# A change to a kernel

A Trainium2 kernel in raw Bass. Each change is traced through the code before it is run; then its result is given, and at the end why.

## The inputs

From the reference program:

~~~python
kernel_name = 'mk_flamingo_gated_d2_seqx_r4_42fb79'
~~~

The reference program's inputs, by name, type and shape:

~~~text
x: float32 [32, 128, 256]
ctx_1024: float32 [32, 128, 256]
fside_BxS2_0: float32 [32, 128]
g_xattn: float32 [2]
g_ffn: float32 [2]
L0_xattn_w_q: float32 [256, 256]
L0_xattn_b_q: float32 [256]
L0_xattn_w_k: float32 [256, 256]
L0_xattn_b_k: float32 [256]
L0_xattn_w_v: float32 [256, 256]
L0_xattn_b_v: float32 [256]
L0_xattn_w_o: float32 [256, 256]
L0_xattn_b_o: float32 [256]
L0_ffn_gamma: float32 [256]
L0_ffn_beta: float32 [256]
L0_ffn_Wg: float32 [8, 256]
L0_ffn_bg: float32 [8]
L0_ffn_W1: float32 [8, 1024, 256]
L0_ffn_b1: float32 [8, 1024]
L0_ffn_W2: float32 [8, 256, 1024]
L0_ffn_b2: float32 [8, 256]
L1_xattn_Wq: float32 [256, 256]
L1_xattn_Wk: float32 [256, 256]
L1_xattn_Wv: float32 [256, 256]
L1_xattn_Wo: float32 [256, 256]
L1_ffn_slot_query: float32 [1, 16, 256]
L1_ffn_d_Wq: float32 [256, 256]
L1_ffn_d_Wk: float32 [256, 256]
L1_ffn_d_Wv: float32 [256, 256]
L1_ffn_d_Wo: float32 [256, 256]
L1_ffn_d_bq: float32 [256]
L1_ffn_d_bk: float32 [256]
L1_ffn_d_bv: float32 [256]
L1_ffn_d_bo: float32 [256]
L1_ffn_c_Wq: float32 [256, 256]
L1_ffn_c_Wk: float32 [256, 256]
L1_ffn_c_Wv: float32 [256, 256]
L1_ffn_c_Wo: float32 [256, 256]
L1_ffn_c_bq: float32 [256]
L1_ffn_c_bk: float32 [256]
L1_ffn_c_bv: float32 [256]
L1_ffn_c_bo: float32 [256]
L1_ffn_e_ln_g: float32 [16, 256]
L1_ffn_e_ln_b: float32 [16, 256]
L1_ffn_e_W1: float32 [16, 256, 1024]
L1_ffn_e_b1: float32 [16, 1024]
L1_ffn_e_Wg: float32 [16, 256, 1024]
L1_ffn_e_bg: float32 [16, 1024]
L1_ffn_e_W2: float32 [16, 1024, 256]
L1_ffn_e_b2: float32 [16, 256]
~~~

## The kernel

This version passes the check below. Parts that the changes do not touch are left out, as marked.

~~~python
import itertools
from contextlib import ExitStack
import numpy as np
import concourse.bass as bass
from concourse import mybir
ALU = mybir.AluOpType
ACT = mybir.ActivationFunctionType
AX = mybir.AxisListType.X
F32 = mybir.dt.float32
I32 = mybir.dt.int32
U32 = mybir.dt.uint32
F32R = mybir.dt.float32r
BF16 = mybir.dt.bfloat16
P = 128
B, D, H = 32, 256, 16
DH = D // H
C = D // P
HC = H // C
G = 4
E0, F0 = 8, 1024
E1, F1, NS = 16, 1024, 16
# ... lines 22 to 28 stand in the diff
DUMP = E0 * ROWS_EACH
ARENA = 33776
# ... lines 31 to 37 stand in the diff
class Track:
    def __init__(self, sem, steps, items, base=0):
        self.sem, self.steps, self.items, self.base = sem, steps, items, base
    def at(self, item, step):
        if isinstance(item, int):
            item = min(item, self.items - 1)
        return item * len(self.steps) + (self.steps.index(step) + 1 + self.base)
def build(nc, a, out):
    ctx = ExitStack()
    with ctx:
        def sb(name, shape, dt=F32):
            return ctx.enter_context(nc.sbuf_tensor(name, shape, dt))
        def sem(name):
            return ctx.enter_context(nc.semaphore(name))
# ... lines 52 to 54 left out
        w_sb = sb("w_sb", [P, len(WEIGHTS), C, D])
# ... lines 56 to 60 left out
        gates = sb("gates", [P, 4])
        tg = sb("tg", [P, 4])
        qcol = sb("qcol", [P, 3, C])
# ... lines 64 to 68 left out
        bvm = sb("bvm", [P, C, 2])
        pick = sb("pick", [P, 4, P], BF16)
        ident_b = sb("ident_b", [P, P], BF16)
# ... lines 72 to 77 stand in the diff
        slot_f = sb("slot_f", [P, 2, B])
        slot_i = sb("slot_i", [P, 2, B], I32)
        next_row = sb("next_row", [P, E0])
# ... lines 81 to 85 left out
        arena_at = nc.sbuf_base
        arena = sb("arena", [P, ARENA])
        cv = {}
        at = 0
# ... lines 90 to 94 left out
        col = {n: col_sb[:, i] for i, n in enumerate(COLS)}
        place = [0]
        def carve(*shape):
            n = int(np.prod(shape))
            v = arena[:, place[0]:place[0] + n]
            place[0] += n
            if len(shape) > 1:
                names = [f"d{i}" for i in range(len(shape))]
                v = v.rearrange(f"p ({' '.join(names)}) -> p {' '.join(names)}", **dict(zip(names[1:], shape[1:])))
            return v
        def rounded(name, first, *shape):
            return nc.alloc_sbuf_tensor_at(name, [P, *shape], F32R, offset=arena_at + 4 * first)
        ctxT = carve(2, C, P)
# ... lines 108 to 110 left out
        kbd = carve(3, C, 2, P)
        pT = carve(G, 4 * P)
        vz = carve(3, H, 2, DH)
# ... lines 114 to 119 left out
        m2 = nc.alloc_sbuf_tensor_at("m2", [P, G, 8, 4], BF16, offset=arena_at + 4 * place[0])
# ... lines 121 to 142 left out
        place[0] = max(place[0], 13568)
# ... lines 144 to 151 left out
        place[0] = ring_end
        route_at = place[0]
# ... lines 154 to 167 left out
        shift2 = carve(E0)
        nblk = carve(E0)
# ... lines 170 to 175 stand in the diff
        dst = carve(E0)
        ucmp = carve(UNITS, E0)
        uprod = carve(UNITS, E0)
# ... lines 179 to 183 left out
        place[0] = 0
# ... lines 185 to 194 left out
        assert place[0] <= attention_end, place[0]
        place[0] = max(attention_used, 12224)
# ... lines 197 to 206 stand in the diff
        sc = carve(C, P)
        pn = carve(C, P)
        pnT = carve(C, P)
        mk = carve(C, HC, NS)
        smx = carve(2)
# ... lines 212 to 225 stand in the diff
        hT = carve(C, 4, P)
        us = carve(F1)
        gs = carve(F1)
# ... lines 229 to 232 left out
        mv1 = carve(2)
        rs1 = carve(2)
# ... lines 235 to 250 stand in the diff
        cpT = carve(2, 2 * C, P)
        cout = carve(2, 2, D)
# ... lines 253 to 255 left out
        psS = ctx.enter_context(nc.psum_tensor("psS", [P, 2, 512], F32))
        psT = ctx.enter_context(nc.psum_tensor("psT", [P, 2, 512], F32))
        ps = [psS[:, 0, :], psS[:, 1, :], psT[:, 0, :], psT[:, 1, :]]
# ... lines 259 to 275 left out
        def pipeline(eng, body, first=-2, last=B + 4, steady=(4, B - 2)):
# ... lines 277 to 280 left out
                body(2 * j + 1, 1)
            for k in range(steady[1], last):
# ... lines 283 to 289 stand in the diff
        ld_ring_sw = [sem(f"ld_ring_sw{i}") for i in range(RING)]
        ring_ready, first_hi = sem("ring_ready"), sem("first_hi")
# ... lines 292 to 305 left out
        def attention(L):
# ... lines 307 to 309 left out
            ld_ctx = [sem(n + "ld_ctx0"), sem(n + "ld_ctx1")]
            pre_p = track(n + "pre_p", "K V xT Q")
            s_p = track(n + "s_p", "h0 h1")
# ... lines 313 to 318 left out
            m_a = track(n + "m_a", "mT")
# ... lines 320 to 322 left out
            out_v = track(n + "out_v", "den att x")
# ... lines 324 to 333 left out
            else:
# ... lines 335 to 341 left out
                x2_p = track(n + "x2_p", "pT av")
                x2_a = track(n + "x2_a", "pT")
# ... lines 344 to 355 stand in the diff
                        sp.dma_start(w_sb[:, 4:].rearrange("p n c d -> p (n c d)"), a["weights"][:, 4 * C * D:])\
                            .then_inc(ld_w, 16)
                    if not A and 0 <= k < EARLY_SETS:
                        sp.dma_start(set_at(k).rearrange("p e f -> p (e f)"), a["wset"][k]).then_inc(ld_set[k], 16)
                    if not A and k == EARLY_SETS:
                        sp.dma_start(dead[:, 0:12 * P], a["slots"]).then_inc(ld_slots, 16)
# ... lines 362 to 370 stand in the diff
                    if valid(k + 3) and k + 3 >= 2:
                        i = k + 3
                        before(sp, pre_p.sem, pre_p.at(k + 1, "V"))
                        sp.dma_start(ctxT[:, i % 2].rearrange("p c t -> p (c t)"), a["ctxT"][i]).then_inc(ld_ctx[i % 2], 16)
                if not A:
                    for s in st_x:
                        sp.wait_ge(s, 8 * B)
            def tensor(pe):
                def scores(k, h):
                    if valid(k):
                        if h == 0:
                            pe.wait_ge(pre_a.sem, pre_a.at(k, "Q"))
                            before(pe, mx_v.sem, mx_v.at(k - 1, "h1"))
                        else:
# ... lines 385 to 392 stand in the diff
                            pe.wait_ge(m_a.sem, m_a.at(k - 1, "mT"))
# ... lines 394 to 396 left out
                    for c in range(C):
                        if valid(k):
# ... lines 399 to 402 left out
                            if c == 1:
                                last.then_inc(s_p.sem, 1)
# ... lines 405 to 411 left out
                    if valid(k - 1):
                        for j in range(4):
                            for b in range(2):
                                p = slice(32 * (2 - 2 * h + b), 32 * (2 - 2 * h + b) + 32)
                                last = nc.tensor.matmul(psT[:, b, j * P:(j + 1) * P], pick[p, j, :], mT[p, :],
# ... lines 417 to 422 stand in the diff
                    scores(k, 0)
                    if valid(k - 2):
                        pe.wait_ge(av_a.sem, av_a.at(k - 2, "av"))
                        before(pe, out_v.sem, out_v.at(k - 3, "x"))
# ... lines 427 to 429 left out
                    if valid(k + 1):
                        pe.wait_ge(ld_ctx[(k + 1) % 2], dma_at(k + 1, (k + 1) % 2))
                        before(pe, m_a.sem, m_a.at(k - 1, "mT"))
                        before(pe, pre_a.sem, pre_a.at(k, "Q"))
# ... lines 434 to 437 left out
                        last.then_inc(pre_p.sem, 1)
# ... lines 439 to 441 left out
                        last.then_inc(pre_p.sem, 1)
# ... lines 443 to 473 left out
                        before(pe, rk_v.sem, rk_v.at(k - 4, "run") if valid(k - 4) else 0)
# ... lines 475 to 513 left out
                        before(pe, x2_a.sem, x2_a.at(k - 5, "pT"))
# ... lines 515 to 519 left out
                        pe.wait_ge(x2_a.sem, x2_a.at(k - 5, "pT"))
# ... lines 521 to 527 left out
                        before(pe, pre_a.sem, pre_a.at(k + 1, "Q"))
# ... lines 529 to 536 left out
                            before(pe, rk_v.sem, rk_v.at(k - 4, "run") if valid(k - 4) else 0)
# ... lines 538 to 545 left out
            def scalar(act):
                for k in steps:
# ... lines 548 to 584 left out
                        before(act, pre_p.sem, pre_p.at(k, "Q"))
                        nc.scalar.copy(xT.rearrange("p c t -> p (c t)"), ps[5][:, 0:D]).then_inc(pre_a.sem, 1)
                    if valid(k - 2):
                        act.wait_ge(o_p.sem, o_p.at(k - 2, "aT"))
                        before(act, o_p.sem, o_p.at(k - 3, "O"))
                        nc.scalar.copy(aT.rearrange("p c t -> p (c t)"), ps[7][:, 0:D]).then_inc(av_a.sem, 1)
                    if A and valid(k - 3):
                        act.wait_ge(rt_p.sem, rt_p.at(k - 3, "xnT"))
                        nc.scalar.copy(xnT.rearrange("p c t -> p (c t)"), ps[4][:, 0:D]).then_inc(rt_a.sem, 1)
                    if valid(k - 1):
                        act.wait_ge(st_p.sem, st_p.at(k - 1, "b"))
                        nc.scalar.activation(pT[:, 0:2, :], psT[:, :, :], ACT.Exp,
                                             bias=0.0 if A else fsT[:, k - 1:k]).then_inc(ex_a.sem, 1)
                    if not A and k == B + 4:
                        queries_out(act, 0, 6)
                    if not A and valid(k - 5):
                        act.wait_ge(x2_p.sem, x2_p.at(k - 5, "pT"))
                        before(act, x2_p.sem, x2_p.at(k - 6, "av"))
                        nc.scalar.copy(pnT.rearrange("p c t -> p (c t)"), ps[5][:, 0:D]).then_inc(x2_a.sem, 1)
                    if valid(k + 1):
                        act.wait_ge(pre_p.sem, pre_p.at(k + 1, "Q"))
# ... lines 606 to 610 left out
                    if valid(k):
                        act.wait_ge(m_p.sem, m_p.at(k, "mT"))
                        nc.scalar.copy(mT[:, :], ps[6][:, 0:P]).then_inc(m_a.sem, 1)
                    if not A and valid(k - 4):
                        act.wait_ge(x1_v.sem, x1_v.at(k - 4, "neg"))
                        before(act, x2_v.sem, x2_v.at(k - 5, "pn"))
                        for c in range(C):
# ... lines 618 to 624 stand in the diff
                        nc.vector.bn_stats(stat[:, 1, :], x_all[:, ln_i + 1]).then_inc(n2_v.sem, 1)
                    if A and valid(sl_i):
# ... lines 627 to 638 left out
                        nc.vector.scalar_tensor_tensor(out=rv, in0=cv["lnmul"], scalar=mv[:, 1, 1:2], in1=cv["lnadd"],
                                                       op0=ALU.mult, op1=ALU.add).then_inc(n2_v.sem, 1)
                    if not A and valid(sl_i):
                        dve.wait_ge(x1_a.sem, x1_a.at(sl_i, "e1"))
                        nc.vector.reciprocal(srz, sz).then_inc(x2_v.sem, 1)
                        dve.wait_ge(x2_v.sem, x2_v.at(sl_i, "rz"))
                        before(dve, x2_p.sem, x2_p.at(sl_i - 1, "pT"))
                        nc.vector.tensor_tensor(pn, sc, srz[:, :, None].to_broadcast([P, C, P]), ALU.mult)\
                            .then_inc(x2_v.sem, 1)
                    if valid(cur):
                        dve.wait_ge(s_p.sem, s_p.at(k, "h0"))
# ... lines 650 to 652 left out
                    if not A and valid(ln_i):
                        dve.wait_ge(out_v.sem, out_v.at(ln_i, "x"))
# ... lines 655 to 697 left out
                        dve.wait_ge(rk_v.sem, rk_v.at(sl_i, "run"))
# ... lines 699 to 712 left out
                        dve.wait_ge(s_p.sem, s_p.at(k, "h1"))
                        nc.vector.tensor_reduce(mx[:, 2:4, :], psS.rearrange("p b (j t) -> p b j t", j=4), AX, ALU.max,
                                                negate=True).then_inc(mx_v.sem, 1)
                        dve.wait_ge(mx_v.sem, mx_v.at(k, "h1"))
# ... lines 717 to 762 left out
                    if not A and valid(sl_i):
                        dve.wait_ge(x2_p.sem, x2_p.at(sl_i, "av"))
                        before(dve, x2_v.sem, x2_v.at(sl_i - 1, "sum"))
                        nc.vector.tensor_tensor(mk, ps[5][:, 0:D].rearrange("p (c h s) -> p c h s", c=C, h=HC),
                                                cv["mask8"][:, None, :, None].to_broadcast([P, C, HC, NS]),
                                                ALU.mult).then_inc(x2_v.sem, 1)
# ... lines 769 to 773 left out
                    if not A and valid(sl_i):
                        dve.wait_ge(x2_v.sem, x2_v.at(sl_i, "mask"))
                        nc.vector.tensor_reduce(oT_all[:, :, :, sl_i], mk.rearrange("p c h s -> p c s h"), AX,
                                                ALU.add).then_inc(x2_v.sem, 1)
# ... lines 778 to 784 left out
            def gpsimd(pool):
# ... lines 786 to 789 left out
                def gather(i):
                    before(pool, mix_v.sem, mix_v.at(i - 2, "y1"))
                    for c in range(2):
                        nc.gpsimd.indirect_dma_start(out=yg[:, i % 2, c, :], out_offset=None, in_=ys_dram[:, :],
                                                     in_offset=bass.IndirectOffsetOnAxis(
# ... lines 795 to 800 stand in the diff
                    if not A and valid(k + 3) and k >= -1:
                        gather(k + 3)
                    if A and valid(k - 3):
                        pool.wait_ge(n2_v.sem, n2_v.at(k - 3, "rv"))
                        before(pool, n2_v.sem, n2_v.at(k - 4, "shift"))
                        nc.gpsimd.tensor_tensor(rq, rv, mhalf[:, :].to_broadcast([P, 2]), ALU.pow).then_inc(n2_g.sem, 1)
# ... lines 807 to 839 left out
        def routing():
            def sync(sp):
                sp.wait_ge(a0_last["o"].sem, a0_last["o"].at(B - 1, "O"))
                sp.dma_start(b1_sb.rearrange("p e f -> p (e f)"), a["b1"].partition_broadcast(P)).then_inc(ld_b1, 16)
                sp.wait_ge(route_v.sem, route_v.at(0, "rows"))
                rows = nc.values_load_multi_w_load_instructions(next_i[0:1, 0:E0], engines=[sp.engine],
                                                                min_val=0, max_val=DUMP)[1]
                for e in range(E0):
                    sp.dma_start(xs_dram[bass.ds(rows[e], P), :], zero[:, :])\
                        .then_inc(tails, 16)
            def vector(dve):
# ... lines 851 to 854 left out
                dve.wait_ge(a0_last["run"].sem, a0_last["run"].at(B - 1, "run"))
# ... lines 856 to 883 left out
                tt(ex, top_val[:, :, :], top_val[:, :, 0, None].to_broadcast([P, B, E0]), ALU.subtract).then_inc(s, 1)
            def scalar(act):
                act.wait_ge(route_v.sem, route_v.at(0, "ex"))
                nc.scalar.activation(ex.rearrange("p b e -> p (b e)"), ex.rearrange("p b e -> p (b e)"), ACT.Exp)\
                    .then_inc(route_a, 1)
# ... lines 889 to 912 left out
                tt(wts[:, c, :], ex[:, :, c], rr2, ALU.mult)
# ... lines 914 to 919 stand in the diff
            x_a = track("m0_x_a", "hi off", UNITS)
            x_v = track("m0_x_v", "lo", UNITS)
            ge_a = track("m0_ge_a", "h0 h1", UNITS)
            tp_a = track("m0_tp_a", "a b", UNITS)
            b1_v = track("m0_b1_v", "h0 h1", UNITS)
# ... lines 925 to 931 left out
            def sync(sp):
                def first_row(j):
                    return sp.value_load(unit_s[0:1, j:j + 1], min_val=0, max_val=DUMP)
                def rows_in(j):
                    sp.dma_start(xs[:, j % 2, :], xs_dram[bass.ds(first_row(j), P), :]).then_inc(ld_xs[j % 2], 16)
                sp.wait_ge(route_v.sem, route_v.at(0, "unit_e"))
                for s in scat:
                    sp.wait_ge(s, 16 * B)
                sp.wait_ge(tails, 16 * E0)
                rows_in(0)
                rows_in(1)
                sp.dma_start(b2_sb.rearrange("p e d -> p (e d)"), a["b2"].partition_broadcast(P)).then_inc(ld_b2, 16)
                for j in range(UNITS + 1):
# ... lines 945 to 955 stand in the diff
                for e in range(RING, E0):
                    r = e % RING
                    units_done = pool.value_load(cend_i[0:1, e - RING:e - RING + 1], min_val=1, max_val=UNITS + 1)
# ... lines 959 to 1022 left out
            def scalar(act):
                for j in range(-1, UNITS + 1):
                    u = j % 2
                    if ok(j - 1):
                        for q, bank in ((0, 3), (1, 4)):
                            act.wait_ge(tp_p.sem, tp_p.at(j - 1, "ab"[q]))
                            before(act, dn_p.sem, dn_p.at(j - 2, "y") if j >= 2 else 0)
                            nc.scalar.copy(hT_hi[:, 4 * q:4 * q + 4, :], ps[bank][:, :]).then_inc(tp_a.sem, 1)
                    if ok(j):
                        for h in range(2):
                            act.wait_ge(b1_v.sem, b1_v.at(j, f"h{h}"))
                            v = hid[:, u, h * 512:(h + 1) * 512]
                            nc.scalar.activation(v, v, ACT.Gelu).then_inc(ge_a.sem, 1)
                    if ok(j + 1):
                        act.wait_ge(x_p.sem, x_p.at(j + 1, "x"))
                        before(act, up_p.sem, up_p.at(j - 1, "h1"))
                        for c in range(C):
                            last = nc.scalar.activation(xT_hi[:, 1 - u, c, :], ps[0][:, c * P:(c + 1) * P], ACT.Identity,
                                                        bias=col["beta"][:, c:c + 1], scale=col["gamma"][:, c:c + 1])
                        last.then_inc(x_a.sem, 1)
                        act.wait_ge(x_a.sem, x_a.at(j + 1, "hi"))
                        before(act, x_v.sem, x_v.at(j, "lo"))
                        for c in range(C):
                            last = nc.scalar.activation(xoff[:, c, :], xT_hi[:, 1 - u, c, :], ACT.Identity,
                                                        bias=nbeta[:, c:c + 1])
                        last.then_inc(x_a.sem, 1)
            def vector(dve):
# ... lines 1050 to 1055 stand in the diff
                    u = j % 2
                    if ok(j):
# ... lines 1058 to 1064 left out
                    if ok(j):
                        for h in range(2):
                            dve.wait_ge(up_p.sem, up_p.at(j, f"h{h}"))
                            before(dve, tp_p.sem, tp_p.at(j - 2, "ab"[h]))
                            nc.vector.tensor_tensor(hid[:, u, h * 512:(h + 1) * 512], ps[up_banks[u][h]][:, :],
                                                    b1_sb[:, bass.ds(es[j], 1), h * 512:(h + 1) * 512].rearrange("p o f -> p (o f)"),
                                                    ALU.add).then_inc(b1_v.sem, 1)
                    if ok(j + 1):
                        dve.wait_ge(x_a.sem, x_a.at(j + 1, "off"))
                        before(dve, up_p.sem, up_p.at(j - 1, "h1"))
                        for c in range(C):
                            last = nc.vector.scalar_tensor_tensor(out=xT_lo[:, 1 - u, c, :], in0=ps[0][:, c * P:(c + 1) * P],
# ... lines 1077 to 1082 stand in the diff
                            dve.wait_ge(ld_b2, 16)
                        before(dve, st_ys[1 - u], 16 * ((j - 1) // 2))
                        nc.vector.tensor_tensor(yb[:, 1 - u, :], ps[5][:, 0:D],
                                                b2_sb[:, bass.ds(es[j - 1], 1), :].rearrange("p o d -> p (o d)"), ALU.add)\
                            .then_inc(y_v.sem, 1)
# ... lines 1088 to 1144 stand in the diff
            T = E1 // 4
            FC = F1 // P
            pj = Track(e_p, ["o", "gb", "hT"], T)
# ... lines 1148 to 1152 left out
            kv_p, kv_a = track("m1_kv_p", "kv", T), track("m1_kv_a", "kv", T)
            ve2 = track("m1_v2", "m0 m1 tb y", T)
            m1_last.update(kv=kv_a, y=ve2)
# ... lines 1156 to 1162 stand in the diff
                for h in range(2):
                    sp.wait_ge(set_used, 5 * T - 1 + h)
                    b = slice(h * B // 2, (h + 1) * B // 2)
                    sp.dma_start(x_end[:, b], x_dram[b].rearrange("b p d -> p b d")).then_inc(ld_end[h], 16)
# ... lines 1167 to 1376 left out
        def combine():
            n = "c_"
            N = B // 2
            st_out = [sem(n + "st_out0"), sem(n + "st_out1")]
            s_p = track(n + "s_p", "s", N)
# ... lines 1382 to 1397 left out
            def sync(sp):
                for i in range(N):
                    sp.wait_ge(o_v.sem, o_v.at(i, "out"))
                    for b in range(2):
                        sp.dma_start(out[2 * i + b], cout[:, i % 2, b, :]).then_inc(st_out[i % 2], 16)
                for s in st_out:
                    sp.wait_ge(s, 16 * N)
# ... lines 1405 to 1431 left out
                        before(pe, t_a.sem, t_a.at(i - 2, "pT"))
# ... lines 1433 to 1442 left out
                        pe.wait_ge(t_a.sem, t_a.at(i - 1, "pT"))
# ... lines 1444 to 1451 left out
            def scalar(act):
                def values(q, half):
                    act.wait_ge(v_p.sem, v_p.at(q, "v"))
                    before(act, o_p.sem, o_p.at(2 * q - 3, "o"))
                    for j in (2 * half, 2 * half + 1):
                        nc.scalar.copy(cvo[:, q % 2, j].rearrange("p c d -> p (c d)"), ps[3 + j][:, :]).then_inc(v_a.sem, 1)
                values(0, 0)
                values(0, 1)
                for i in range(N + 1):
                    if ok(i - 1):
                        act.wait_ge(t_p.sem, t_p.at(i - 1, "pT"))
                        before(act, o_p.sem, o_p.at(i - 3, "o"))
                        nc.scalar.copy(cpT[:, (i - 1) % 2].rearrange("p c t -> p (c t)"), ps[2][:, :]).then_inc(t_a.sem, 1)
                    if ok(i):
                        act.wait_ge(s_v.sem, s_v.at(i, "sub"))
                        v = csc[:, i % 2].rearrange("p b d -> p (b d)")
                        nc.scalar.activation(v, v, ACT.Exp).then_inc(e_a.sem, 1)
                    if i % 2 == 1 and i < N - 1:
                        values((i + 1) // 2, 0)
                    if i % 2 == 0 and 2 <= i < N:
                        values(i // 2, 1)
            def vector(dve):
                for i in range(N + 2):
# ... lines 1475 to 1491 left out
                    if ok(i):
# ... lines 1493 to 1499 left out
                        before(dve, t_p.sem, t_p.at(i - 1, "pT"))
                        nc.vector.tensor_tensor(heads(cpn), heads(e), r[:, :, None].to_broadcast([P, 2 * H, NS]), ALU.mult)\
                            .then_inc(p_v.sem, 1)
            def gpsimd(pool):
                pool.wait_ge(m1_last["kv"].sem, m1_last["kv"].at(B // 8 - 1, "kv"))
                for i in range(N):
                    before(pool, s_p.sem, s_p.at(i - 2, "s"))
# ... lines 1507 to 1514 left out
        def setup():
            def sync(sp):
                sp.dma_start(x_all[:, 1], a["x"][0]).then_inc(ld_x[0], 16)
                sp.dma_start(x_all[:, 2], a["x"][1]).then_inc(ld_x[1], 16)
                for dst, src in ((const[:, :], a["const"]),
                                 (w_sb[:, 0:4].rearrange("p n c d -> p (n c d)"), a["weights"][:, 0:4 * C * D]),
                                 (col_sb[:, :, :].rearrange("p n c -> p (n c)"), a["cols"]),
                                 (wg_sb[:, :, :].rearrange("p c e -> p (c e)"), a["wg"]),
                                 (row_sb[:, :, :].rearrange("p n d -> p (n d)"), a["rows"].partition_broadcast(P)),
# ... lines 1524 to 1529 stand in the diff
                nc.vector.memset(zero[:, :], 0.0).then_inc(setup_v, 1)
# ... lines 1531 to 1548 left out
                    nc.vector.tensor_scalar(pick[:, j, :], ones[:, :], cv["pick"][:, j:j + 1], None, ALU.mult)
# ... lines 1550 to 1564 left out
            def tensor(pe):
                pe.wait_ge(setup_v, 3)
                pe.wait_ge(ld_const, 16 * 7)
                for c in range(C):
                    last = nc.tensor.matmul(ps[0][:, 0:D], pT[:, c, 0:P], w["o0"][:, c, :], start=c == 0, stop=c == C - 1)
                last.then_inc(setup_p, 1)
                for c in range(C):
                    last = nc.tensor.matmul(ps[1][:, 0:E0], pT[:, C + c, 0:P], wg_sb[:, c, :], start=c == 0, stop=c == C - 1)
                last.then_inc(setup_p, 1)
            def scalar(act):
                act.wait_ge(ld_const, 16 * 7)
                nc.scalar.activation(tg[:, :], gates[:, :], ACT.Tanh).then_inc(setup_a, 1)
            return sync, tensor, scalar, vector, None
        def run(*stages):
            with nc.Block() as block:
                of = [[s[n] for s in stages if s[n]] for n in range(5)]
                def chained(n):
                    def program(e):
                        for p in of[n]:
                            p(e)
                    return program
                if of[0]:
                    block.sync(chained(0))
                if of[1]:
                    block.tensor(chained(1))
                if of[2]:
                    block.scalar(chained(2))
                if of[3]:
                    block.vector(chained(3))
# ... lines 1594 to 1602 stand in the diff
        return m.reshape(-1, P, m.shape[-1]).transpose(1, 0, 2).reshape(P, -1)
# ... lines 1604 to 1613 left out
    const = np.concatenate([np.eye(P), t[:, None] < t[None, :], t[:, None] // DH == np.arange(HC),
                            np.broadcast_to(np.arange(E0), (P, E0)), np.broadcast_to(P * np.arange(B), (P, B)),
# ... lines 1616 to 1623 stand in the diff
    w12 = np.concatenate([
        f["L0_ffn_W1"].transpose(0, 2, 1).reshape(E0, C, P, F0).transpose(0, 2, 1, 3).reshape(E0, P, C * F0),
# ... lines 1626 to 1636 left out
    for t4 in range(E1 // 4):
        for m in (f[p + "e_W1"], f[p + "e_Wg"]):
            for c in range(C):
                sets.append(m[4 * t4:4 * t4 + 4, c * P:(c + 1) * P, :].transpose(1, 0, 2).reshape(P, -1))
# ... lines 1641 to 1652 stand in the diff
        "w12": w12, "b1": f["L0_ffn_b1"].reshape(1, -1), "b2": f["L0_ffn_b2"].reshape(1, -1),
    }
# ... lines 1655 to 1666 left out
~~~

## The check

Each version is built for the chip and then run in the instruction-level simulator with its race detector on. The run must end, and the outputs must be finite and agree with the reference within bounds. A version can fail by a data race, a semaphore race, a deadlock, NaN or inf, wrong values, a read of memory that it has not written, or a refusal by the build. The simulator fills memory that was never written with NaN and refuses most reads of bytes that still belong to an earlier tile.

## Change 1, to the kernel above

~~~diff
--- before.py
+++ after.py
@@ -22,7 +22,7 @@
 UNITS = 2 * B + E0 - 1
 RING = 2
 SETS = 6
-EARLY_SETS = 3
+EARLY_SETS = 4
 EARLY_PAIRS = 6
 TOKENS = B * P
 ROWS_EACH = TOKENS + P
@@ -31,7 +31,7 @@
 EPS = 1e-5
 QSCALE = 0.25
 CONSTS = {"ident": 128, "tri": 128, "mask8": 8, "iota8": 8, "thr": 32, "iotau": UNITS, "first": 8, "dsh": 8,
-          "parity": 2, "odd": 1, "pick": 4, "mask16": 16, "lnmul": 2, "lnadd": 2}
+          "parity": 2, "pick": 4, "part": 2, "mine": 8, "mask16": 16, "lnmul": 2, "lnadd": 2}
 WEIGHTS = ["q0", "k0", "v0", "o0", "q1", "k1", "v1", "o1", "dv", "do", "cq", "ck", "cv", "co"]
 ROWS = ["bo0", "dbv", "dbo", "cbo"]
 COLS = ["bq0", "bk0", "bv0", "dbq", "dbk", "cbq", "cbk", "cbv", "gamma", "beta"]
@@ -72,6 +72,9 @@
         both_rows = sb("both_rows", [P, P], F32R)
         before_r = sb("before_r", [P, P], F32R)
         fsT = sb("fsT", [P, B])
+        fs3 = sb("fs3", [P, B // 8, P], BF16)
+        mine = sb("mine", [P, 8], BF16)
+        qac = sb("qac", [P, C])
         top_val = sb("top_val", [P, B, 8])
         top_idx = sb("top_idx", [P, B, 2])
         idx8 = sb("idx8", [P, 8], U32)
@@ -170,6 +173,10 @@
         cend = carve(E0)
         assert place[0] <= ARENA, place[0]
         place[0] = route_at
+        fs_raw = carve(B // 8 * P)
+        fs_rest = carve(B // 8 * P)
+        fs_part = nc.alloc_sbuf_tensor_at("fs_part", [P, B // 8 * P], BF16, offset=arena_at + 4 * place[0])
+        place[0] = route_at
         cnt = carve(E0)
         cnt_w = carve(E0)
         blk = carve(E0, B)
@@ -197,10 +204,6 @@
         layer1_shared = place[0]
         wset = carve(EARLY_SETS, 4, F1)
         oT_all = carve(C, NS, B)
-        fourth = place[0]
-        fsr = rounded("fsr", place[0], B, P)
-        fs_both = fsr[:, :, :].bitcast(F32)
-        carve(B, P)
         fifth = place[0]
         yg = carve(2, 2, D)
         dVb = carve(2, D)
@@ -212,14 +215,7 @@
         snx = carve(2)
         sz = carve(2)
         srz = carve(2)
-        qa = carve(C, D)
-        qac = carve(C)
         assert place[0] <= fifth + 4 * F1 <= ARENA, (place[0], fifth)
-        prep_w = pT.rearrange("p g t -> p (g t)")[:, 0:2 * C * D].rearrange("p (n c d) -> p n c d", n=2, c=C)
-        fs_raw = wset[:, 0]
-        slotT = ctxT[:, 0, 0, 0:C * NS].rearrange("p (c s) -> p c s", c=C)
-        sqT = ctxT[:, 0, 1, 0:C * NS].rearrange("p (c s) -> p c s", c=C)
-        qbd = kbd[:, 0, :, 0, :].rearrange("p c (h s) -> p c h s", h=HC)
         place[0] = 0
         orow = carve(4, D)
         hrow = carve(D)
@@ -235,16 +231,23 @@
         sixth = place[0]
         assert sixth + 4 * F1 <= layer1_shared, (sixth, layer1_shared)
         def set_at(n):
-            at = [0, 0, 0, fourth, fifth, sixth][n % SETS]
-            return arena[:, at:at + 4 * F1].rearrange("p (e f) -> p e f", e=4) if n % SETS >= EARLY_SETS else wset[:, n % SETS]
+            if n % SETS < EARLY_SETS:
+                return wset[:, n % SETS]
+            at = fifth if n % SETS == EARLY_SETS else sixth
+            return arena[:, at:at + 4 * F1].rearrange("p (e f) -> p e f", e=4)
         dead = w_sb[:, 0:8].rearrange("p n c d -> p (n c d)")
         sel = dead[:, 0:4 * P].rearrange("p (t r) -> p t r", t=4)
+        prep_w = w_sb[:, 0:2]
+        slotT = dead[:, 2 * C * D:2 * C * D + C * NS].rearrange("p (c s) -> p c s", c=C)
+        sqT = dead[:, 2 * C * D + C * NS:2 * C * D + 2 * C * NS].rearrange("p (c s) -> p c s", c=C)
+        qbd = dead[:, 2 * C * D + 2 * C * NS:2 * C * D + 2 * C * NS + C * P].rearrange("p (c h s) -> p c h s", c=C, h=HC)
+        qa = w_sb[:, 3]
         small = dead[:, 4 * P:8 * P].rearrange("p (n d) -> p n d", n=2)
         bias1 = dead[:, 8 * P:12 * P]
         v2 = dead[:, 16 * P:32 * P].rearrange("p (c e s b) -> p c e s b", c=C, e=2, s=NS)
         x_end = wset[:, 0:2].rearrange("p n e f -> p (n e f)").rearrange("p (b d) -> p b d", b=B)
         cvo = wset[:, 2].rearrange("p e f -> p (e f)").rearrange("p (n j c d) -> p n j c d", n=2, j=4, c=C)
-        place[0] = fourth
+        place[0] = layer1_shared + 3 * 4 * F1
         ckb = carve(2, 2, C, HC, NS)
         csc = carve(2, 2, D)
         cpn = carve(2, D)
@@ -283,7 +286,10 @@
                 body(k, k % 2)
         def valid(i):
             return not isinstance(i, int) or 0 <= i < B
-        a0_last, a1_last, m1_last = {}, {}, {}
+        a0_last, a1_last, m0_last, m1_last = {}, {}, {}, {}
+        ld_prep, ld_set, ld_slots = sem("ld_prep"), [sem(f"ld_set{i}") for i in range(SETS)], sem("ld_slots")
+        prep_p, prep_v = sem("prep_p"), sem("prep_v")
+        ld_fs, fs_v = sem("ld_fs"), sem("fs_v")
         ld_end = [sem("ld_end0"), sem("ld_end1")]
         q_p, q_a = track("q_p", "q", B // 2), track("q_a", "q", B // 2)
         ld_ring = [sem(f"ld_ring{i}") for i in range(RING)]
@@ -344,12 +350,17 @@
                 x2_v = track(n + "x2_v", "rz pn mask sum")
                 st_x = [sem(n + "st_x0"), sem(n + "st_x1")]
                 end_g = track(n + "end_g", "x")
-                a1_last.update(v=x2_v, o=out_v, m=m_a, s=s_p)
+                a1_last.update(ctx=ld_ctx, v=x2_v, o=out_v, m=m_a, s=s_p)
             steps = range(-2, B + 4 if A else B + 5)
             def sync(sp):
-                for i in range(2):
+                for i in range(2 if A else 0):
                     sp.dma_start(ctxT[:, i].rearrange("p c t -> p (c t)"), a["ctxT"][i]).then_inc(ld_ctx[i], 16)
                 for k in steps:
+                    if A and k == B:
+                        sp.wait_ge(pre_p.sem, pre_p.at(B - 1, "Q"))
+                        for n_, name in enumerate(("dq", "dkT")):
+                            sp.dma_start(prep_w[:, n_].rearrange("p c d -> p (c d)"), a[name]).then_inc(ld_prep, 16)
+                        sp.dma_start(slotT, a["slotT"].rearrange("p (c s) -> p c s", c=C)).then_inc(ld_prep, 16)
                     if A and 0 <= k < RING:
                         sp.dma_start(ring_raw[:, k, :], a["w12"][k]).then_inc(ld_ring[k], 16)
                     if A and k == RING:
@@ -362,9 +373,6 @@
                     if not A and valid(k - 4):
                         sp.wait_ge(end_g.sem, end_g.at(k - 4, "x"))
                         sp.dma_start(x_dram[k - 4], x_all[:, k - 3]).then_inc(st_x[k % 2], 16)
-                    if not A and k == B:
-                        sp.wait_ge(s_p.sem, s_p.at(B - 1, "h1"))
-                        sp.dma_start(set_at(3).rearrange("p e f -> p (e f)"), a["wset"][3]).then_inc(ld_set[3], 16)
                     if A and valid(k + 4) and k + 4 >= 2:
                         before(sp, ln_v.sem, ln_v.at(k + 2, "stats"))
                         sp.dma_start(x_all[:, k + 5], a["x"][k + 4]).then_inc(ld_x[k % 2], 16)
@@ -385,8 +393,9 @@
                             pe.wait_ge(mx_v.sem, mx_v.at(k, "h0"))
                         if not A:
                             for b in range(2):
-                                p = slice(32 * (2 * h + b), 32 * (2 * h + b) + 2)
-                                nc.tensor.matmul(psS[:, b, :], both_rows[p, :], fsr[p, k, None, :].to_broadcast([2, 4, P]),
+                                p = slice(32 * (2 * h + b), 32 * (2 * h + b) + 32)
+                                nc.tensor.matmul(psS[:, b, :], mine[p, k % 8:k % 8 + 1].to_broadcast([32, P]),
+                                                 fs3[p, k // 8, None, :].to_broadcast([32, 4, P]),
                                                  start=True, stop=False, skip_group_check=True)
                     if valid(k - 1):
                         if h == 0:
@@ -417,6 +426,25 @@
                                                         start=False, stop=j == 3, skip_group_check=True)
                         last.then_inc(st_p.sem, 1)
                 for k in steps:
+                    if A and k == B + 2:
+                        pe.wait_ge(ld_prep, 48)
+                        for m in range(C):
+                            for c in range(C):
+                                last = nc.tensor.matmul(ps[2][:, m * NS:(m + 1) * NS], prep_w[:, 0, c, m * P:(m + 1) * P],
+                                                        slotT[:, c, :], start=c == 0, stop=c == C - 1)
+                        last.then_inc(prep_p, 1)
+                    if A and k == B + 3:
+                        pe.wait_ge(prep_v, 3)
+                        for c in range(C):
+                            for m in range(C):
+                                last = nc.tensor.matmul(ps[1][:, c * D + m * P:c * D + (m + 1) * P],
+                                                        prep_w[:, 1, m, c * P:(c + 1) * P],
+                                                        qbd[:, m, :, :].rearrange("p h s -> p (h s)"), start=True, stop=True)
+                        last.then_inc(prep_p, 1)
+                        for m in range(C):
+                            last = nc.tensor.matmul(ps[2][:, m:m + 1], qbd[:, m, :, :].rearrange("p h s -> p (h s)"),
+                                                    col["dbk"][:, m:m + 1], start=True, stop=True)
+                        last.then_inc(prep_p, 1)
                     if not A and k == B + 4:
                         pe.wait_ge(m_a.sem, m_a.at(B - 1, "mT"))
                         queries(pe, 0, 6)
@@ -618,7 +646,30 @@
                             nc.scalar.activation(sc[:, c, :], sc[:, c, :], ACT.Exp, bias=snx[:, c:c + 1],
                                                  accum_out=sz[:, c:c + 1]).then_inc(x1_a.sem, 1)
             def vector(dve):
+                if not A:
+                    nc.vector.memset(m2[:, :, :, :].rearrange("p g e j -> p (g e j)"), 0.0)
                 for k in steps:
+                    if A and k == 1:
+                        dve.wait_ge(ld_fs, 32)
+                        nc.vector.tensor_copy(mine[:, :], cv["mine"])
+                        nc.vector.tensor_copy(fs_part[:, :], fs_raw).then_inc(fs_v, 1)
+                        dve.wait_ge(fs_v, 1)
+                        nc.vector.scalar_tensor_tensor(out=fs_rest, in0=fs_part[:, :], scalar=cv["part"][:, 0:1], in1=fs_raw,
+                                                       op0=ALU.mult, op1=ALU.add).then_inc(fs_v, 1)
+                        dve.wait_ge(fs_v, 2)
+                        nc.vector.tensor_copy(fs_part[:, :], fs_rest).then_inc(fs_v, 1)
+                        dve.wait_ge(fs_v, 3)
+                        nc.vector.scalar_tensor_tensor(out=fs3[:, :, :].rearrange("p n t -> p (n t)"), in0=fs_part[:, :],
+                                                       scalar=cv["part"][:, 1:2], in1=fs_rest, op0=ALU.mult, op1=ALU.add)
+                    if A and k == B + 2:
+                        dve.wait_ge(prep_p, 1)
+                        for m in range(C):
+                            nc.vector.tensor_scalar(sqT[:, m, :], ps[2][:, m * NS:(m + 1) * NS], QSCALE, qcol[:, 1, m:m + 1],
+                                                    ALU.mult, ALU.add).then_inc(prep_v, 1)
+                        dve.wait_ge(prep_v, 2)
+                        nc.vector.tensor_tensor(qbd, sqT[:, :, None, :].to_broadcast([P, C, HC, NS]),
+                                                cv["mask8"][:, None, :, None].to_broadcast([P, C, HC, NS]), ALU.mult)\
+                            .then_inc(prep_v, 1)
                     cur, nxt, out_i, ln_i, rt_i, sl_i = k, k + 2, k - 2, k - 3, k - (3 if A else 4), k - (4 if A else 5)
                     if A and valid(ln_i):
                         dve.wait_ge(out_v.sem, out_v.at(ln_i, "x"))
@@ -795,6 +846,8 @@
                                                          ap=slot_i[:, c, i:i + 1].bitcast(U32), axis=0))\
                             .then_inc(ld_y[i % 2], 16)
                 if not A:
+                    for u in range(2):
+                        pool.wait_ge(m0_last["ys"][u], 16 * ((UNITS + 1 - u) // 2))
                     gather(0)
                     gather(1)
                 for k in steps:
@@ -914,6 +967,7 @@
         def moe0():
             ld_xs = [sem("ld_xs0"), sem("ld_xs1")]
             st_ys = [sem("st_ys0"), sem("st_ys1")]
+            m0_last["ys"] = st_ys
             x_p = track("m0_x_p", "x", UNITS)
             up_p = track("m0_up_p", "h0 h1", UNITS)
             tp_p = track("m0_tp_p", "a b", UNITS)
@@ -945,11 +999,14 @@
                     if ok(j + 2):
                         sp.wait_ge(x_p.sem, x_p.at(j, "x"))
                         rows_in(j + 2)
+                    if j == UNITS:
+                        sp.wait_ge(b1_v.sem, b1_v.at(UNITS - 1, "h1"))
+                        for i in range(2):
+                            sp.dma_start(ctxT[:, i].rearrange("p c t -> p (c t)"), a["ctxT"][i])\
+                                .then_inc(a1_last["ctx"][i], 16)
                     if ok(j - 1):
                         sp.wait_ge(y_v.sem, y_v.at(j - 1, "y"))
                         sp.dma_start(ys_dram[(j - 1) * P:j * P, :], yb[:, (j - 1) % 2, :]).then_inc(st_ys[(j - 1) % 2], 16)
-                for u in range(2):
-                    sp.wait_ge(st_ys[u], 16 * ((UNITS + 1 - u) // 2))
             def gpsimd(pool):
                 pool.sem_inc(dn_p.sem, dn_p.base)
                 pool.wait_ge(route_v.sem, route_v.at(0, "wait"))
@@ -1050,6 +1107,9 @@
                 def expert(j):
                     return nc.values_load_multi_w_load_instructions(unit_e[0:1, j:j + 1], engines=[dve.engine],
                                                                     min_val=0, max_val=E0 - 1)[1][0]
+                dve.wait_ge(prep_p, 3)
+                nc.vector.tensor_copy(qa.rearrange("p c d -> p (c d)"), ps[1][:, :])
+                nc.vector.tensor_copy(qac[:, :], ps[2][:, 0:C])
                 dve.wait_ge(ld_b1, 16)
                 es = {}
                 for j in range(-1, UNITS + 1):
@@ -1077,6 +1137,8 @@
                                                                   scalar=col["gamma"][:, c:c + 1], in1=xoff[:, c, :],
                                                                   op0=ALU.mult, op1=ALU.subtract)
                         last.then_inc(x_v.sem, 1)
+                    if j == UNITS:
+                        nc.vector.memset(vz[:, :, :, 1, :], 1.0)
                     if ok(j - 1):
                         dve.wait_ge(dn_p.sem, dn_p.at(j - 1, "y"))
                         if j == 1:
@@ -1088,57 +1150,6 @@
                     if j == 3:
                         slots_and_weights(dve)
             return sync, tensor, scalar, vector, gpsimd
-        ld_prep, ld_set, ld_slots = sem("ld_prep"), [sem(f"ld_set{i}") for i in range(SETS)], sem("ld_slots")
-        prep_p, prep_v = sem("prep_p"), sem("prep_v")
-        ld_fs, fs_hi = sem("ld_fs"), sem("fs_hi")
-        def prepare():
-            def sync(sp):
-                for n, name in enumerate(("dq", "dkT")):
-                    sp.dma_start(prep_w[:, n].rearrange("p c d -> p (c d)"), a[name]).then_inc(ld_prep, 16)
-                sp.dma_start(slotT, a["slotT"].rearrange("p (c s) -> p c s", c=C)).then_inc(ld_prep, 16)
-                sp.dma_start(fs_raw.rearrange("p e f -> p (e f)"), a["fside"].partition_broadcast(P)).then_inc(ld_fs, 16)
-                sp.dma_start(fsT[:, :], a["fsideT"]).then_inc(ld_fs, 16)
-            def tensor(pe):
-                pe.wait_ge(ld_prep, 48)
-                for m in range(C):
-                    for c in range(C):
-                        last = nc.tensor.matmul(ps[0][:, m * NS:(m + 1) * NS], prep_w[:, 0, c, m * P:(m + 1) * P],
-                                                slotT[:, c, :], start=c == 0, stop=c == C - 1)
-                last.then_inc(prep_p, 1)
-                pe.wait_ge(prep_v, 3)
-                for c in range(C):
-                    for m in range(C):
-                        last = nc.tensor.matmul(ps[1][:, c * D + m * P:c * D + (m + 1) * P],
-                                                prep_w[:, 1, m, c * P:(c + 1) * P],
-                                                qbd[:, m, :, :].rearrange("p h s -> p (h s)"), start=True, stop=True)
-                last.then_inc(prep_p, 1)
-                for m in range(C):
-                    last = nc.tensor.matmul(ps[2][:, m:m + 1], qbd[:, m, :, :].rearrange("p h s -> p (h s)"),
-                                            col["dbk"][:, m:m + 1], start=True, stop=True)
-                last.then_inc(prep_p, 1)
-            def scalar(act):
-                act.wait_ge(ld_fs, 32)
-                nc.scalar.copy(fsr.rearrange("p b t -> p (b t)"), fs_raw.rearrange("p e f -> p (e f)")).then_inc(fs_hi, 1)
-            def vector(dve):
-                nc.vector.memset(vz[:, :, :, 1, :], 1.0)
-                nc.vector.memset(m2[:, :, :, :].rearrange("p g e j -> p (g e j)"), 0.0)
-                dve.wait_ge(prep_p, 1)
-                for m in range(C):
-                    nc.vector.tensor_scalar(sqT[:, m, :], ps[0][:, m * NS:(m + 1) * NS], QSCALE, qcol[:, 1, m:m + 1],
-                                            ALU.mult, ALU.add).then_inc(prep_v, 1)
-                dve.wait_ge(prep_v, 2)
-                nc.vector.tensor_tensor(qbd, sqT[:, :, None, :].to_broadcast([P, C, HC, NS]),
-                                        cv["mask8"][:, None, :, None].to_broadcast([P, C, HC, NS]), ALU.mult)\
-                    .then_inc(prep_v, 1)
-                dve.wait_ge(prep_p, 3)
-                nc.vector.tensor_copy(qa.rearrange("p c d -> p (c d)"), ps[1][:, :])
-                nc.vector.tensor_copy(qac, ps[2][:, 0:C])
-                dve.wait_ge(fs_hi, 1)
-                dve.wait_ge(ld_fs, 32)
-                nc.vector.scalar_tensor_tensor(out=fsr.rearrange("p b t -> p (b t)"), in0=fs_both.rearrange("p b t -> p (b t)"),
-                                               scalar=cv["odd"], in1=fs_raw.rearrange("p e f -> p (e f)"),
-                                               op0=ALU.mult, op1=ALU.add)
-            return sync, tensor, scalar, vector, None
         def moe1():
             e_p, e_a, e_v, e_g = sem("m1_p"), sem("m1_a"), sem("m1_v"), sem("m1_g")
             set_used = sem("m1_set_used")
@@ -1156,7 +1167,7 @@
             tile_pairs = [[i for i in range(EARLY_PAIRS, B // 2) if (i - EARLY_PAIRS) // 3 == t] for t in range(T)]
             def sync(sp):
                 sp.wait_ge(a1_last["v"].sem, a1_last["v"].at(B - 1, "sum"))
-                for n in range(EARLY_SETS + 1, 6 * T):
+                for n in range(EARLY_SETS, 6 * T):
                     if n >= SETS:
                         sp.wait_ge(set_used, n - SETS + 1)
                     sp.dma_start(set_at(n).rearrange("p e f -> p (e f)"), a["wset"][n]).then_inc(ld_set[n % SETS], 16)
@@ -1524,6 +1535,8 @@
                                  (bg_sb[:, :], a["bg"].partition_broadcast(P)),
                                  (gates[:, :], a["gates"].partition_broadcast(P))):
                     sp.dma_start(dst, src).then_inc(ld_const, 16)
+                sp.dma_start(fs_raw, a["fside"]).then_inc(ld_fs, 16)
+                sp.dma_start(fsT[:, :], a["fsideT"]).then_inc(ld_fs, 16)
                 sp.wait_ge(setup_v, 1)
                 sp.dma_start(xs_dram[DUMP:DUMP + P, :], zero[:, :]).then_inc(zeroed, 16)
             def vector(dve):
@@ -1594,9 +1607,7 @@
                 if of[4]:
                     block.gpsimd(chained(4))
         run(setup())
-        run(attention(0), routing(), moe0())
-        run(prepare())
-        run(attention(1), moe1(), combine())
+        run(attention(0), routing(), moe0(), attention(1), moe1(), combine())
 def arrange(i):
     f = {k: np.ascontiguousarray(v) for k, v in i.items()}
     def chunks(m):
@@ -1616,8 +1627,8 @@
                             np.broadcast_to(np.arange(UNITS), (P, UNITS)),
                             np.broadcast_to(ROWS_EACH * np.arange(E0), (P, E0)),
                             np.broadcast_to([ROWS_EACH] * (E0 - 1) + [DUMP], (P, E0)),
-                            (t[:, None] // DH) % 2 == np.arange(2), -(t[:, None] % 2),
-                            (t[:, None] % 32 < 12) & (t[:, None] % 4 == np.arange(4)),
+                            (t[:, None] // DH) % 2 == np.arange(2),                             (t[:, None] % 32 < 12) & (t[:, None] % 4 == np.arange(4)),
+                            np.where(t[:, None] % 32 % 3 > np.arange(2), -1, 0), t[:, None] % 32 // 3 == np.arange(8),
                             t[:, None] // DH == np.arange(2 * HC) % HC,
                             np.broadcast_to([1.0, 1.0 + EPS], (P, 2)), np.broadcast_to([EPS, EPS * EPS], (P, 2))],
                            axis=1).astype(np.float32)
@@ -1641,12 +1652,15 @@
         for q in range(2):
             m = f[p + "e_W2"][4 * t4:4 * t4 + 4, 512 * q:512 * (q + 1), :].reshape(4, 4, P, D)
             sets.append(m.transpose(2, 0, 1, 3).reshape(P, -1))
+    fside = np.zeros((4, 32, B // 8, P), np.float32)
+    fside[:, 0:24] = np.repeat(f["fside_BxS2_0"].reshape(B // 8, 8, P).transpose(1, 0, 2), 3, axis=0)
+    fside = fside.reshape(P, -1)
     s = {
         "dq": chunks(f[p + "d_Wq"]), "dkT": chunks(f[p + "d_Wk"].T),
         "slotT": f[p + "slot_query"][0].T.reshape(C, P, NS).transpose(1, 0, 2).reshape(P, -1),
         "slots": slots, "wset": np.stack(sets),
         "x": f["x"], "ctxT": f["ctx_1024"].reshape(B, P, C, P).transpose(0, 3, 2, 1).reshape(B, P, C * P),
-        "fside": f["fside_BxS2_0"].reshape(1, -1), "fsideT": f["fside_BxS2_0"].T, "gates": np.concatenate([f["g_xattn"], f["g_ffn"]]).reshape(1, 4),
+        "fside": fside, "fsideT": f["fside_BxS2_0"].T, "gates": np.concatenate([f["g_xattn"], f["g_ffn"]]).reshape(1, 4),
         "weights": np.concatenate([chunks(m) for m in squares], axis=1),
         "rows": np.stack(rows).reshape(1, -1), "cols": np.stack(cols).reshape(-1, P).T,
         "wg": chunks(f["L0_ffn_Wg"].T), "bg": f["L0_ffn_bg"].reshape(1, E0), "const": const,
~~~

### Trace

1. Hunks in order.
- EARLY_SETS goes from 3 to 4; CONSTS loses `odd` and gains `part` and `mine`.
- New SBUF: `fs3`, `mine`, `qac`. `fs_raw`, `fs_rest` and `fs_part` overlay the arena at `route_at`.
- `fsr` is dropped, `wset` grows to four sets, and `set_at` and the combine base are rewritten.
- `prep_w`, `slotT`, `sqT`, `qbd` and `qa` move into `w_sb[:, 0:4]`.
- Semaphores are declared earlier. The layer-0 sync loads the prep inputs at k == B.
- The set-3 load at k == B in layer 1 goes. Scores use `mine`/`fs3`.
- Prep matmuls run at k == B+2 and B+3 (ps[2], ps[1]); DVE does fs work at k == 1 and prep work at B+2.
- Pool waits `m0_last["ys"]`. moe0's sync loads ctx at j == UNITS and drops its `st_ys` wait.
- moe0's DVE copies `qa`/`qac` and sets `vz`. `prepare` is removed.
- moe1 loads start at EARLY_SETS. Setup loads fs. The three later blocks become one. `arrange` gains a new `fside`.

2. Space. Before: wset 12288 + oT_all 1024 + fsr 4096 = 17408 floats up to `fifth`. After: 16384 + 1024 = 17408. With `layer1_shared` at 12224, `fifth` is 29632 and `fifth + 4*F1` is 33728, under 33776. The assert sits at the same value as before, and `qa` has left the carve. New plain SBUF is 1024 + 16 + 8 bytes plus 36 in const. The total cannot be formed, but the growth is about 1 KiB.

3. Does `fs_raw` run past the arena? It needs 512 + 512 + 256 = 1280 floats from `route_at`. The routing carves there include blk 256, ucmp 568 and uprod 568, already 1392, and those are asserted within ARENA. That covers it.

4. Does combine at `layer1_shared + 12288` hit something live? The printed carves are ckb 1024, csc 1024, cpn 512, cpT 1024, cout 1024 = 4608, so cout's end reaches 512 into `oT_all`. Combine's Pool waits for `kv` of the last tile. `oT_all` belongs to the slot output that feeds moe1, and the DVE, ACT and PE parts of combine follow moe1 on their own queues. Set 3 shared the combine base before too (`fourth`).

5. fside values. Partition 32q + 3i + r holds batch 8n + i. For r = 0, `part` is (0, 0): fs_rest = raw, fs3 = bf16(raw). For r = 1 it is (-1, 0): rest = raw - hi, fs3 = bf16(rest). For r = 2 it is (-1, -1): fs3 = rest - bf16(rest). The sum over three rows restores about 24 bits. Partitions 24..31 give `t%32//3` = 8 or more, so `mine` is 0 there and fside is zeros, never NaN. At k = 0 column 0 and n = 0; at k = 13 column 5 and n = 1; at k = 31 column 7 and n = 3. All correct.

6. Const order: CONSTS says parity, pick, part, mine, mask16; the concatenation gives parity, pick, part, mine, mask16. Widths 2, 4, 2, 8, 16 match.

7. Operand rules. The scores matmul takes bf16 on both sides with K = 32 at partitions 0/32 (h0) and 64/96 (h1), the same starts as before. Each writes 512 columns, one bank. The step-0 stationary lies inside the column-step range that the Trainium skill's TensorE page gives for fast weight load.

8. DVE fs chain at k == 1: `ld_fs` gets two increments and the wait is 32, the full sum. `fs_v` 1, 2, 3 separate each read from the prior write. The last write of `fs3` has no increment. PE reads it only in layer 1, after many later DVE increments on a FIFO engine. `fsT`, read by ACT, is ordered through the same DVE wait.

9. Do the prep loads overwrite live weights? `dq`, `dkT` and `slotT` land on q0, k0 and v0. The line `sp.wait_ge(pre_p.sem, pre_p.at(B - 1, "Q"))` follows K, V, xT and Q of the last item, since Q is the last step. `qbd` ends at 1024 + 64 + 256 = 1344, inside v0.

10. Does `qa` overwrite o0 too early? DVE waits `prep_p` 3, raised at PE step B+3. O of item B-1 comes at k-2, so step B+1, and the skill's TensorE page says matmuls complete in program order. Closed. Layer 1's `slots` DMA covers columns 0..1535 and qa starts at 1536: disjoint.

11. Prep handshake. PE at B+2 raises `prep_p` to 1; DVE at B+2 makes `prep_v` 1, 2, 3; PE at B+3 waits 3 and then raises `prep_p` to 2 and 3. SP loads at k == B. No cycle appears.

12. PSUM in prep. ps[2] belongs to psT, last read by ACT's Exp of item B-1 at k = B; av of that item needs `pT`, so PE has passed that read by B+2. ps[1] belongs to psS, whose last max reads precede mT. The ranking banks stand in left-out lines.

13. Can moe0 overwrite ps[1]/ps[2] before the `qa` copies? The copies open moe0's vector, ahead of the first `x_v`. The transposes of `xs` use ps[0]. The up matmul needs `xT_lo`, so its lo part follows the copies. Whether its first write waits on `x_v` stands in the left-out tensor part; nothing printed shows a race.

14. Removed barrier before layer 1. SP's last wait in moe0 is `y_v` of unit 70, which implies that PE and ACT have finished their units, so wset loads hit no compute reader. The last yb store may still be reading; yb's address is left out, so no overlap is shown. The gather reads `ys_dram` after waits of 16*36 and 16*35, matching 36 even and 35 odd units.

15. ctxT and `vz` while the last unit still runs. ctxT waits `b1_v` of unit 70, h1; `vz` is set by DVE after its own h1 add. What lies there? `b1_sb` (8*1024 = 8192 floats) loads only after attention 0's O, which suggests that it overlays the attention area, and h1 is its last read. The layout lines are left out, but the `b1_v` wait suits it. PE reads `vz` only after later DVE increments in layer 1.

16. Does xT in ps[5] collide with moe0's y add? The layer-1 transpose needs x mixed from gathered rows, which need every y stored. K and V banks are not printed.

17. moe1 loads: sets 0..3 load at k = 0..3, then n = 4..23 follow `sum` of item 31; each set's first increment occurs once. `a1_last["ctx"]` and `m0_last["ys"]` are filled when the stage functions are called, before the programs run.

18. Weighing: no fault follows from printed lines. The riskiest new accesses are the `vz` and ctxT writes before the last unit ends, the ctxT writes closed as far as visible by `b1_v.at(UNITS - 1, "h1")`. Next come the `qa` reads of ps[1]/ps[2] against the up banks. If it fails, a data race is likeliest; the forecast is a pass.

Verdict before the run: it passes the check (chance of passing: 69 in 100).

### Result

The version passed the check. It also gave the right result on a Trainium2 chip.

## Why change 1 passed

A near version deadlocked:

~~~text
DeadlockException: Deadlock detected!
simulate(): machine quiescent with 61 timeline(s) still parked — deadlock:
  core 0 I-1743: parked on SemWait { wait: SyncWait { sync_type: semaphore, id: 213, ant_name: Some("m1_set_used"), wait_mode: sem_ge_imm, wait_value: Some(5), wait_reg: None }, receive_overhead_ns: 0 }
  core 0 I-21669: parked on SemWait { wait: SyncWait { sync_type: semaphore, id: 117, ant_name: Some("ld_set4"), wait_mode: sem_ge_imm, wait_value: Some(16), wait_reg: None }, receive_overhead_ns: 29 }
[cut]
~~~

From that version to this one:

~~~diff
--- before.py
+++ after.py
@@ -1168,5 +1168,5 @@
             def sync(sp):
                 sp.wait_ge(a1_last["v"].sem, a1_last["v"].at(B - 1, "sum"))
-                for n in range(EARLY_SETS + 1, 6 * T):
+                for n in range(EARLY_SETS, 6 * T):
                     if n >= SETS:
                         sp.wait_ge(set_used, n - SETS + 1)
~~~

The easy break is the handover of expert sets between attention 1 and `moe1`. The change takes `EARLY_SETS` from 3 to 4 and deletes the load of `set_at(3)` at `k == B`. The `if not A and 0 <= k < EARLY_SETS` branch now loads sets 0 to 3, so the later loop must begin at 4. `for n in range(EARLY_SETS, 6 * T):` does, giving n = 4..23 with T = 4, so every set is loaded once.

The near version kept `EARLY_SETS + 1` and began at 5. Set 4 was then loaded by neither loop. Its message shows one instruction parked on `ld_set4` >= 16, which only the load of n = 4 could supply first. Another is parked on `m1_set_used` >= 5: in `n - SETS + 1` with SETS = 6 that is n = 10, whose slot is 10 % 6 = 4. The load that could next raise `ld_set4` thus waited for a set to be used, and the consumer (likely the matmuls, whose wait is left out) waited for that slot. The rule comes from the code and the message: a wait needs an increment not itself behind that wait.

The simulator and the chip run both gave the right result.

The trace in hindsight. The forecast was right. Step 17 holds the deciding line, "sets 0..3 load at k = 0..3, then n = 4..23", but briefly, and the last step ranks other accesses as riskier.

Step 3 is unsupported in "those are asserted within ARENA": the printed `assert place[0] <= ARENA` stands after `cend`, before `place[0]` is reset to `route_at` and `blk`, `ucmp` and `uprod` are carved; any later assert is left out. Its sums, 1280 and 1392, are right.

Steps 12, 13, 14, 15 and 16 rested partly on left-out lines: ranking banks, up banks, the address of `yb`, the arena layout and the K and V banks. The simulator pass shows that its race detector raised nothing there; the printed lines explain it only in part.

To carry over. When a constant that splits loads between an early loop and a later one changes, and a separate load between them is removed, list the indices each loop covers and check that every awaited semaphore gets its first increment.
